# A change to a kernel

A Trainium2 kernel in raw Bass for eight cores. Each change is traced through the code before it is run; then its result is given, and at the end why.

## The inputs

From the reference program:

~~~python
kernel_name = 'mk_xattn_ffn_d2_seqx_r4_240d0e'
~~~

The reference program's inputs, by name, type and shape, before any split over the cores:

~~~text
x: float32 [16, 112, 512]
ctx_1024: float32 [16, 375, 256]
L0_xattn_Wq: float32 [512, 512]
L0_xattn_bq: float32 [512]
L0_xattn_Wk: float32 [256, 512]
L0_xattn_bk: float32 [512]
L0_xattn_Wv: float32 [256, 512]
L0_xattn_bv: float32 [512]
L0_xattn_Wkv_dca: float32 [256, 1024]
L0_xattn_bkv_dca: float32 [1024]
L0_xattn_qn_w: float32 [32]
L0_xattn_qn_b: float32 [32]
L0_xattn_kn_w: float32 [32]
L0_xattn_kn_b: float32 [32]
L0_xattn_kn_dca_w: float32 [32]
L0_xattn_kn_dca_b: float32 [32]
L0_xattn_Wo: float32 [512, 512]
L0_xattn_bo: float32 [512]
L0_ffn_select_weight: float32 [8, 512, 8]
L0_ffn_select_mean_diff: float32 [8, 512]
L0_ffn_imp_center: float32 [8]
L0_ffn_imp_slope: float32 [8]
L0_ffn_lora_update: float32 [8, 512, 8]
L0_ffn_lora_degen: float32 [8, 512, 8]
L0_ffn_bias_w: float32 [8, 512]
L0_ffn_debias_w: float32 [8, 512]
L1_xattn_Wq: float32 [512, 2048]
L1_xattn_Wk: float32 [256, 2048]
L1_xattn_Wv: float32 [256, 2048]
L1_xattn_Wo: float32 [2048, 512]
L1_xattn_gq: float32 [128]
L1_xattn_gk: float32 [128]
L1_ffn_W_router: float32 [512, 8]
L1_ffn_W_gate: float32 [512, 1376]
L1_ffn_W_up: float32 [512, 1376]
L1_ffn_W_down: float32 [1376, 512]
L1_ffn_sA_gate: float32 [512, 8]
L1_ffn_sB_gate: float32 [8, 1376]
L1_ffn_sA_up: float32 [512, 8]
L1_ffn_sB_up: float32 [8, 1376]
L1_ffn_sA_down: float32 [1376, 8]
L1_ffn_sB_down: float32 [8, 512]
L1_ffn_A_gate: float32 [8, 512, 8]
L1_ffn_B_gate: float32 [8, 8, 1376]
L1_ffn_A_up: float32 [8, 512, 8]
L1_ffn_B_up: float32 [8, 8, 1376]
L1_ffn_A_down: float32 [8, 1376, 8]
L1_ffn_B_down: float32 [8, 8, 512]
L1_ffn_expert_bias: float32 [8]
~~~

## The kernel

This version passes the check below. Parts that the changes do not touch are left out, as marked.

~~~python
import concourse.bass as bass
from concourse import mybir
from contextlib import ExitStack
FP32, FP32R = mybir.dt.float32, mybir.dt.float32r
ALU = mybir.AluOpType
ACT = mybir.ActivationFunctionType
AXX = mybir.AxisListType.X
CORES = 8
B, S, D, C = 16 // CORES, 112, 512, 256
KV, ND = 375, 16
NM = KV - ND
P = 128
DT, CT = D // P, C // P
KR = 125
KT = KV // KR
H = 16
G = 4
NG = H // G
HD0 = D // H
HD1 = 128
# ... lines 21 to 46 left out
class TokenNorm:
# ... lines 48 to 58 left out
    def apply(self, dve, b, x, out):
        dve.wait_ge(self.roots, b + 1)
        return dve.tensor_scalar(out, x, self.mean_var[:, 0:1], self.root[:, :], ALU.subtract, ALU.mult)
class AllTokensNorm:
# ... lines 63 to 77 left out
    def apply(self, dve, b, x, out):
        return dve.tensor_scalar(out, x, self.mean_var[:, b, 0:1], self.root[:, bass.ds(b, 1)], ALU.subtract, ALU.mult)
# ... lines 80 to 95 left out
def phase_attention0(nc, A, pre, ident, neg_half, x_all):
# ... lines 97 to 101 left out
    with ExitStack() as ctx:
        sb, bank, sem = tools(nc, ctx, "a0")
        wq, wk, wv = sb("wq", [P, DT, D]), sb("wk", [P, CT, D]), sb("wv", [P, CT, D])
        wd, wo = sb("wd", [P, CT, 2 * D]), sb("wo", [P, DT, D])
# ... lines 106 to 112 left out
        dcaT = sb("dcaT", [P, CT, DR])
# ... lines 114 to 121 left out
        probs, probsT = sb("probs", [S, 4, KV]), sb("probsT", [KR, 2, KT, G, S])
        nmax, sums, rsum = sb("nmax", [S, 4, 2]), sb("sums", [S, 4, 2]), sb("rsum", [S, 4, 2])
        oT = sb("oT", [P, NG, S])
        proj = [bank("proj0"), bank("proj1")]
        tbank = bank("tbank")
        sbank = [bank("s0"), bank("s1")]
        ptbank, obank, wbank = bank("pt"), bank("o"), bank("w")
# ... lines 129 to 138 left out
        pt_out, o_done, xn_ready, x_biased, x_done = (sem(n) for n in ("pt_out", "o_done", "xn_ready", "x_biased", "x_done"))
# ... lines 140 to 148 left out
        def scores_bank(n):
            return (sbank + (proj if n >= TO_PROJ else [wbank, tbank]))[n % 4]
        def chunk_bank(c, b):
            return wbank if b == 0 and c % 2 else tbank
        def values_bank(t, b):
            return proj[t // 2] if b == 0 else wbank if t == 1 else tbank
        def pt_bank(n):
            return tbank if n >= B * H - 2 * G and n % 2 else ptbank
# ... lines 157 to 163 left out
        def _(sp):
# ... lines 165 to 167 left out
            sp.dma_start(wv[:, :, :], A["a0_wv"].rearrange("(t p) n -> p t n", p=P)).then_inc(w_v, 16)
# ... lines 169 to 181 left out
            for b in range(B):
                sp.dma_start(pre.ctx_tok[0][0:S, b, :, :], A["ctx_rows"][0:S, b, :, :]).then_inc(pre.tok_in, 16)
                sp.dma_start(pre.ctx_tok[0][S:KR, b, :, :], A["ctx_rows"][S:KR, b, :, :]).then_inc(pre.tok_in, 16)
# ... lines 185 to 187 left out
        def _(pool):
# ... lines 189 to 225 left out
            for n, ((rows, hi, lo), arrived, g) in enumerate(((pre.wk, pre.wk_in, 0), (pre.wq, pre.wq_in, 0), (pre.wk, pre.wk_in, 1), (pre.wq, pre.wq_in, 1))):
# ... lines 227 to 229 left out
                pool.tensor_tensor(lo[:, g, :, :].bitcast(FP32R), rows[:, g, :, :], hi[:, g, :, :], ALU.subtract).then_inc(kq_steps, 1)
            pool.wait_ge(kq_steps, 8)
        @block.scalar
        def _(act):
# ... lines 234 to 239 left out
            def take_tokens(b):
                act.wait_ge(units, UB * b + TOKENS)
                act.activation(xnT[:, :, :], proj[1][:, 0:DT * S].rearrange("p (t s) -> p t s", t=DT), ACT.Copy).then_inc(unit_a, 1)
            def values(t, b):
                rows = KR if t < KT - 1 else KR - ND
                act.wait_ge(units, UB * b + VALUES[b][t])
                act.activation(vals[0:rows, b, t, :], values_bank(t, b)[0:rows, :], ACT.Copy).then_inc(vals_out, 1)
# ... lines 247 to 252 left out
            def chunk(c, b):
# ... lines 254 to 258 left out
                act.activation(keysT[:, c, NM:KV], kdT[:, c, b * ND:(b + 1) * ND], ACT.Copy).then_inc(keys_ready, 1)
# ... lines 260 to 267 left out
            def probs_out(n):
# ... lines 269 to 271 left out
                act.activation(probsT[:, (n // G) % 2, :, n % G, :], pt_bank(n)[0:KR, 0:KT * S].rearrange("p (t s) -> p t s", t=KT), ACT.Copy).then_inc(pt_out, 1)
# ... lines 273 to 293 left out
            act.activation(kdT[:, :, :], tbank[:, 0:NG * DR].rearrange("p (g s) -> p g s", g=NG), ACT.Identity,
                           bias=db, scale=dw).then_inc(d_kdt, 1)
            act.wait_ge(d_kdt, 1)
            act.activation(keysT[:, :, NM:KV], kdT[:, :, 0:ND], ACT.Copy).then_inc(keys_ready, 1)
# ... lines 298 to 321 left out
        def _(dve):
            link = Links(dve, vlink, 0)
            def centre_weights():
                dve.wait_ge(w_k, 16)
                heads = wk[:, :, :].rearrange("p t (h d) -> p t h d", h=H)
                link(dve.tensor_reduce(nmean[:, 0:CT, :], heads, AXX, ALU.add))
                link(dve.tensor_scalar(nmean[:, 0:CT, :], nmean[:, 0:CT, :], -1.0 / HD0, None, ALU.mult))
                dve.tensor_tensor(heads, heads, nmean[:, 0:CT, :].unsqueeze(3).broadcast_to([P, CT, H, HD0]), ALU.add).then_inc(wk_centred, 1)
                dve.wait_ge(first_in, 32)
                link(dve.tensor_reduce(nmean[:, CT, :], by_head(bk), AXX, ALU.add))
                link(dve.tensor_scalar(nmean[:, CT, :], nmean[:, CT, :], -1.0 / HD0, None, ALU.mult))
                link(dve.tensor_tensor(by_head(bk), by_head(bk), nmean[:, CT, :].unsqueeze(2).broadcast_to([P, H, HD0]), ALU.add))
# ... lines 334 to 348 left out
            def unit(k, b):
                rows = unit_rows[k]
                dve.wait_ge(units, UB * b + (KEYS[k] if k < KT else QUERIES))
                if k < KT:
                    if b:
                        dve.wait_ge(normed, nth(k, b - 1))
                    dve.tensor_tensor(centred_rows(k), proj[k % 2][0:rows, :], bk[0:rows, :], ALU.add).then_inc(unit_v, 1)
                else:
                    if b:
                        dve.wait_ge(d_knt, 1)
                    dve.tensor_tensor(raw[0:rows, :], proj[k % 2][0:rows, :], bq[0:rows, :], ALU.add).then_inc(unit_v, 1)
# ... lines 360 to 366 left out
            def last_keys():
                dve.wait_ge(d_mm, 1)
                dve.wait_ge(centred, 1)
                dve.tensor_tensor(raw_d, sbank[0][0:DR, :], bd[0:DR, 0:D], ALU.add).then_inc(d_raw, 1)
            def last_values():
                dve.wait_ge(d_mm, 2)
                dve.tensor_copy(vd[:, :], sbank[1][0:DR, :]).then_inc(d_raw, 1)
# ... lines 374 to 377 left out
            def o_out(g, n):
                dve.wait_ge(pvs, n + 1)
                dve.tensor_scalar(oT[:, g, :], obank[:, 0:S], value_bias[:, g:g + 1], None, ALU.add).then_inc(o_done, 1)
            def x_out(b):
                dve.wait_ge(wos, b + 1)
                dve.wait_ge(x_biased, b + 1)
                dve.tensor_tensor(x_all[:, b, :], wbank[0:S, :], x_all[:, b, :], ALU.add).then_inc(x_done, 1)
# ... lines 385 to 417 left out
            for b in range(B):
                for h in range(H):
# ... lines 420 to 434 left out
                    if b:
                        if h == 3:
                            o_out(NG - 1, NG * b - 1)
                        if h == 5:
                            x_out(b - 1)
                    if h in HEADS_AT:
                        o_out(HEADS_AT.index(h), NG * b + HEADS_AT.index(h))
# ... lines 442 to 450 left out
            o_out(NG - 1, NG * B - 1)
            x_out(B - 1)
            dve.wait_ge(x_done, B)
        @block.tensor
        def _(pe):
            def tokens(b):
                pe.wait_ge(xn_ready, b + 1)
                pe.wait_ge(unit_v, EB * b + KEYS_OUT[1])
                for t in range(DT):
                    ins = pe.transpose(proj[1][:, t * S:(t + 1) * S], xn[:, t * P:(t + 1) * P], ident[0:S, 0:S])
                ins.then_inc(units, 1)
            def rows_unit(t, b, w, bank_):
                for c in range(CT):
                    ins = pe.matmul(bank_[0:KR, :], ctxT[:, c, b, t * KR:(t + 1) * KR], w[:, c, :], start=c == 0, stop=c == CT - 1)
                ins.then_inc(units, 1)
            def keys(t, b):
# ... lines 467 to 470 left out
                rows_unit(t, b, wk, proj[t % 2])
            def q_unit(b, half):
                if half == 0:
                    pe.wait_ge(unit_a, b + 1)
                for t in range(2 * half, 2 * half + 2):
                    ins = pe.matmul(proj[1][0:S, :], xnT[:, t, :], wq[:, t, :], start=t == 0, stop=t == DT - 1)
                if half:
                    ins.then_inc(units, 1)
            def values(t, b):
# ... lines 480 to 488 left out
                rows_unit(t, b, wv, values_bank(t, b))
            def chunk(c, b):
# ... lines 491 to 496 left out
                bank_ = chunk_bank(c, b)
                for t in range(KT):
                    pe.transpose(bank_[:, t * KR:(t + 1) * KR], kn[:, t, c * P:(c + 1) * P], ident[0:KR, 0:KR])
                pe.transpose(bank_[:, KV:KV + S], qn[:, c * P:(c + 1) * P], ident[0:S, 0:S]).then_inc(trs, 1)
# ... lines 501 to 512 left out
            def pt(n):
                pe.wait_ge(pnorms, n + 1)
                if n:
                    pe.wait_ge(pt_out, n if pt_bank(n) is pt_bank(n - 1) else n - 1)
# ... lines 517 to 519 left out
            def pv(g, b):
                pe.wait_ge(pt_out, b * H + g * G + G)
# ... lines 522 to 526 left out
                for t in range(KT):
                    for j in range(G):
                        ins = pe.matmul(obank[HD0 * j:HD0 * j + HD0, 0:S], vals[:, b, t, (g * G + j) * HD0:(g * G + j + 1) * HD0],
                                        probsT[:, g % 2, t, j, :], start=t == 0, stop=t == KT - 1)
                ins.then_inc(pvs, 1)
            def out(g, b):
                pe.wait_ge(o_done, b * NG + g + 1)
                if g == 0:
                    if b:
                        pe.wait_ge(x_done, b)
# ... lines 537 to 539 left out
                ins = pe.matmul(wbank[0:S, :], oT[:, g, :], wo[:, g, :], start=g == 0, stop=g == NG - 1)
                if g == NG - 1:
                    ins.then_inc(wos, 1)
            keep_warm(pe, ptbank, ident, WARM)
# ... lines 544 to 549 left out
            for half in range(2):
                q_unit(0, half)
            pe.wait_ge(w_d, 32)
            for half in range(2):
                for c in range(CT):
                    ins = pe.matmul(sbank[half][0:DR, :], dcaT[:, c, :], wd[:, c, half * D:(half + 1) * D],
                                    start=c == 0, stop=c == CT - 1)
# ... lines 557 to 566 left out
            for g in range(NG):
                ins = pe.transpose(tbank[:, g * DR:(g + 1) * DR], kn_d[:, g * P:(g + 1) * P], ident[0:DR, 0:DR])
# ... lines 569 to 614 left out
def phase_select_and_attention1(nc, A, pre, ident, neg_half, x_all):
    SCALE = float(HD1) ** -0.5
    W = G * HD1
    TURNS = NG * B
    HEADS, UNITS = TURNS * G, TURNS * G
# ... lines 620 to 623 left out
    order = ([(i, t) for i in range(B) for t in range(KT)] + [(i, KT) for i in range(B)]
             + [(i, t) for i in range(B, TURNS) for t in range(G)])
# ... lines 626 to 628 left out
    STEPS = range(-1, HEADS + G)
    with ExitStack() as ctx:
        sb, bank, sem = tools(nc, ctx, "a1")
# ... lines 632 to 634 left out
        (tok_rows, tok_lo), (ctxT_rows, ctxT_lo) = pre.ctx_tok, pre.ctxT
        ctx_tok, ctxT = (sb("ctx_tok_hi", [KR, B, KT, C]), tok_lo), (sb("ctxT_hi", [P, CT, B, KV]), ctxT_lo)
# ... lines 637 to 643 left out
        with ExitStack() as early:
# ... lines 645 to 653 left out
            mix_s, mixT_s, upd = sbf("mix", [S, B, W2]), sbf("mixT", [W2, B, S]), sbf("upd", [S, B, D])
            snorm = AllTokensNorm(sbf, lambda name: sem(f"f0_{name}"), neg_half)
        wo_rows, wo = sb("wo_loaded", [P, G, D]), split_sb("wo", [P, G, D])
        wv = sb("wv", [P, CT, W])
        probs, probsT = sb("probs", [S, 4, KV]), split_sb("probsT", [KR, KT, G, S])
        nmax, sums, rsum = sb("nmax", [S, 4]), sb("sums", [S, 4]), sb("rsum", [S, 4])
        mixT, oT = sb("mixT", [P, CT, G * S]), split_sb("oT", [P, G, S])
        proj, tbank = [bank("proj0"), bank("proj1")], bank("t")
        sbank, ptbank = [bank("s0"), bank("s1")], bank("pt")
        mbank = [bank("m0"), bank("m1")]
        wv_in, wo_in = sem("wv_in"), sem("wo_in")
        setup_p, setup_v, setup_t = (sem(f"f0_{n}") for n in ("setup_p", "setup_v", "setup_t"))
        xs_ready, xsT_done, xsT_out, ys, y_out, sq_done = (sem(f"f0_{n}") for n in (
            "xs_ready", "xsT_done", "xsT_out", "ys", "y_out", "sq_done"))
        arg_ready, gate_ready, mix_at, mixT_done, mixT_out, upds, upd_out, x_updated = (sem(f"f0_{n}") for n in (
            "arg_ready", "gate_ready", "mix_at", "mixT_done", "mixT_out", "upds", "upd_out", "x_updated"))
        wk_hi, wk_split, wq_hi, wq_split, wo_hi, wo_split, tok_hi, tok_split, ctxT_hi = (sem(n) for n in (
            "wk_hi", "wk_split", "wq_hi", "wq_split", "wo_hi", "wo_split", "tok_hi", "tok_split", "ctxT_hi"))
        ctxT_split = [sem(f"ctxT_split{b}") for b in range(B)]
        units, trs, scores, pts, mixes, heads_out, wos = (sem(n) for n in (
            "units", "trs", "scores", "pts", "mixes", "heads_out", "wos"))
        t_hi, t_out = sem("t_hi"), sem("t_out")
        msqs, with_eps, roots, scaled = (sem(n) for n in ("msqs", "with_eps", "roots", "scaled"))
        maxes, exps, rsums, pnorms, pt_hi, pt_out = (sem(n) for n in ("maxes", "exps", "rsums", "pnorms", "pt_hi", "pt_out"))
        mix0_out, mix1_out, o_hi, o_out, x_done, xn_ready = (sem(n) for n in (
            "mix0_out", "mix1_out", "o_hi", "o_out", "x_done", "xn_ready"))
        gcol_ready, vl, b_split = sem("gcol_ready"), sem("vl"), sem("b_split")
        block = ctx.enter_context(nc.Block())
        def unit_rows(m):
            return S if order[m][1] == KT else KR
# ... lines 684 to 690 stand in the diff
            return slice(i * count // 2, (i + 1) * count // 2)
        def bank_use(m):
            return m if m < TOKENS_AT else m + B
        def turn_use(i):
            return bank_use(max(m for m in range(UNITS) if order[m][0] == i)) + 1
        def first_use(g):
            return g * B * G - LEAD
        def wq_at(g):
            return first_use(g) - 1
        def wo_low(eng, g, i):
            half = half_of(G, i)
            eng.wait_ge(wo_hi, 2 * g + i + 1)
            eng.tensor_tensor(wo[1][:, half, :].bitcast(FP32R), wo_rows[:, half, :], wo[0][:, half, :], ALU.subtract).then_inc(wo_split, 1)
        @block.sync
        def _(sp):
            load_attention1_kq(sp, A, pre, 2, units, B * G)
            for g in range(NG):
                if g == 1:
                    load_attention1_kq(sp, A, pre, 3, units, 2 * B * G)
                if g:
                    sp.wait_ge(wo_split, 2 * g)
                else:
                    sp.wait_ge(x_updated, B)
                sp.dma_start(wo_rows[:, :, :], A["L1_xattn_Wo"].rearrange("(h p) n -> p h n", p=P)[:, g * G:(g + 1) * G, :]).then_inc(wo_in, 16)
                if g:
                    sp.wait_ge(heads_out, g * B)
                sp.dma_start(wv[:, :, :], A["L1_xattn_Wv"].rearrange("(t p) n -> p t n", p=P)[:, :, g * W:(g + 1) * W]).then_inc(wv_in, 16)
# ... lines 718 to 720 left out
        def _(pool):
# ... lines 722 to 733 left out
            for b in range(1, B):
                pool.wait_ge(ctxT_hi, b + 1)
                pool.tensor_tensor(ctxT[1][:, :, b, :].bitcast(FP32R), ctxT_rows[:, :, b, :], ctxT[0][:, :, b, :], ALU.subtract).then_inc(ctxT_split[b], 1)
# ... lines 737 to 740 left out
                pool.tensor_tensor(msq[0:rows, m % 4, :], msq[0:rows, m % 4, :], eps[0:rows, :], ALU.add).then_inc(with_eps, 1)
                pool.wait_ge(with_eps, m + 1)
                pool.tensor_tensor(root[0:rows, m % 4, :], msq[0:rows, m % 4, :], neg_half[0:rows, :].broadcast_to([rows, G]), ALU.pow).then_inc(roots, 1)
            for m in range(FIRST_Q - 1):
                root_of(m)
            tnorm.root_of(pool)
            root_of(FIRST_Q - 1)
            for b in range(B):
                pool.wait_ge(tok_hi, b + 1)
                pool.tensor_tensor(ctx_tok[1][:, b, :, :].bitcast(FP32R), tok_rows[:, b, :, :], ctx_tok[0][:, b, :, :], ALU.subtract).then_inc(tok_split, 1)
            for m in range(FIRST_Q, LEAD):
                root_of(m)
            def adapter_piece(i):
                hi, (rows, lo) = ((pre.b_gate_hi, pre.b_gate), (pre.b_up_hi, pre.b_up))[i // 4]
                its = slice(i % 4 * EX_F // 4, (i % 4 + 1) * EX_F // 4)
                if i == 0:
                    pool.wait_ge(x_updated, B)
                    pool.wait_ge(pre.adapters_in, pre.ADAPTER_LOADS)
                pool.tensor_copy(hi[:, its].bitcast(FP32R), rows[:, its]).then_inc(b_split, 1)
                pool.wait_ge(b_split, 2 * i + 1)
                pool.tensor_tensor(lo[:, its].bitcast(FP32R), rows[:, its], hi[:, its], ALU.subtract).then_inc(b_split, 1)
            for n in STEPS:
                if n >= 0 and n + LEAD < UNITS:
# ... lines 764 to 771 stand in the diff
            def square(m):
                rows = unit_rows(m)
                act.wait_ge(units, m + 1)
                for j in range(G):
                    cols = slice(j * HD1, (j + 1) * HD1)
                    ins = act.activation(squares[0:rows, m % 4, cols], unit_bank(m)[0:rows, cols], ACT.Square, scale=SCALE,
                                         accum_out=msq[0:rows, m % 4, j:j + 1])
                ins.then_inc(msqs, 1)
            def unit_hi(m):
                i, t = order[m]
                act.wait_ge(trs, bank_use(m) + 1)
                if i >= 2:
                    act.wait_ge(scores, (i - 1) * G)
                if t == KT:
                    out, src = qT[0][:, i % 2, :, :], unit_tbank(m)[:, 0:G * S].rearrange("p (h s) -> p h s", h=G)
                    act.activation(out.bitcast(FP32R), src, ACT.Copy, scale=g_col[:, :]).then_inc(t_hi, 1)
                else:
                    out, src = keysT[0][:, i % 2, :, t * KR:(t + 1) * KR], unit_tbank(m)[:, 0:G * KR].rearrange("p (h s) -> p h s", h=G)
                    act.activation(out.bitcast(FP32R), src, ACT.Copy).then_inc(t_hi, 1)
            def exp(n):
                act.wait_ge(maxes, n + 1)
                if n >= 4:
                    act.wait_ge(pts, n - 3)
                act.activation(probs[:, n % 4, :], sbank[n % 2][0:S, 0:KV], ACT.Exp, bias=nmax[:, n % 4:n % 4 + 1],
                               accum_out=sums[:, n % 4:n % 4 + 1]).then_inc(exps, 1)
            def probs_hi(n):
                i = n // G
                act.wait_ge(pts, n + 1)
                if i >= 1:
                    act.wait_ge(mixes, CT * i)
# ... lines 802 to 812 stand in the diff
            def select_tokens(b):
                act.wait_ge(xsT_done, b + 1)
                act.activation(xsT[:, b, :], sbank[b][:, 0:DT * S], ACT.Copy).then_inc(xsT_out, 1)
            def select_squares(b):
                act.activation(sqx[:, b, :], xs[:, b, :], ACT.Square, accum_out=xx[:, b:b + 1]).then_inc(sq_done, 1)
            def select_mix(b):
                act.wait_ge(mixT_done, b + 1)
                act.activation(mixT_s[:, b, :], sbank[b][0:W2, 0:S], ACT.Copy).then_inc(mixT_out, 1)
            for b in range(B):
                act.wait_ge(pre.ctxT_in[b], 16)
                act.activation(ctxT[0][:, :, b, :].bitcast(FP32R), ctxT_rows[:, :, b, :], ACT.Copy).then_inc(ctxT_hi, 1)
            act.wait_ge(pre.sel_in, pre.SEL_LOADS)
            act.activation(mdsq[:, :], pre.md[:, :], ACT.Square, accum_out=md2[:, :]).then_inc(sq_done, 1)
            act.activation(tables[:, 0:1], ident[0:N, 0:1], ACT.Sigmoid)
            for b in range(B):
                select_tokens(b)
            square(0)
            for b in range(B):
                select_squares(b)
            square(1)
            act.wait_ge(arg_ready, 1)
            act.activation(gate[:, :, :], gate[:, :, :], ACT.Sigmoid).then_inc(gate_ready, 1)
            square(2)
# ... lines 836 to 844 left out
            for b in range(B):
                act.activation(ctx_tok[0][:, b, :, :].bitcast(FP32R), tok_rows[:, b, :, :], ACT.Copy).then_inc(tok_hi, 1)
            unit_hi(2)
            for b in range(B):
                act.wait_ge(trs, TOKENS_AT + b + 1)
                act.activation(xnT[0][:, b, :, :].bitcast(FP32R), sbank[b][:, 0:DT * S].rearrange("p (t s) -> p t s", t=DT), ACT.Copy).then_inc(t_hi, 1)
# ... lines 851 to 857 left out
            for n in STEPS:
                if n >= 1 and n + LEAD - 2 < UNITS:
                    unit_hi(n + LEAD - 2)
                if 0 <= n - 1 < HEADS and n % G != 1:
                    probs_hi(n - 1)
                if 0 <= n + 1 < HEADS:
                    exp(n + 1)
                if 0 <= n - 1 < HEADS and n % G == 1:
# ... lines 866 to 872 left out
                for g in range(NG):
                    if g >= 2 and n == first_use(g) - 3:
                        slot_hi(wk, wk_rows, pre.wk_in, g, slice(0, CT), wk_hi)
                    if g >= 2 and n - wq_at(g) in (0, 1):
                        slot_hi(wq, wq_rows, pre.wq_in, g, half_of(DT, n - wq_at(g)), wq_hi)
                    if n - g * B * G in (4, 5):
                        half = half_of(G, n - g * B * G - 4)
# ... lines 880 to 882 left out
                        act.activation(wo[0][:, half, :].bitcast(FP32R), wo_rows[:, half, :], ACT.Copy).then_inc(wo_hi, 1)
        @block.vector
        def _(dve):
            link = Links(dve, vl, 0)
            def slot_lo(w, loaded, hi_done, g, tiles, done):
                dve.wait_ge(*hi_done)
                dve.tensor_tensor(w[1][:, g % 2, tiles, :].bitcast(FP32R), loaded[:, g % 2, tiles, :], w[0][:, g % 2, tiles, :], ALU.subtract).then_inc(done, 1)
            def scale(m):
# ... lines 891 to 894 left out
                dve.tensor_tensor(kn[0:rows, m % 2, :].rearrange("p (h d) -> p h d", h=G),
                                  unit_bank(m)[0:rows, :].rearrange("p (h d) -> p h d", h=G),
                                  root[0:rows, m % 4, :].unsqueeze(2).broadcast_to([rows, G, HD1]), ALU.mult).then_inc(scaled, 1)
            def unit_lo(m):
                i, t = order[m]
                dve.wait_ge(t_hi, bank_use(m) + 1)
                if t == KT:
                    dve.scalar_tensor_tensor(out=qT[1][:, i % 2, :, :].bitcast(FP32R), in0=unit_tbank(m)[:, 0:G * S].rearrange("p (h s) -> p h s", h=G),
                                             scalar=g_col[:, :], in1=qT[0][:, i % 2, :, :], op0=ALU.mult, op1=ALU.subtract).then_inc(t_out, 1)
                else:
                    cols = slice(t * KR, (t + 1) * KR)
                    dve.tensor_tensor(keysT[1][:, i % 2, :, cols].bitcast(FP32R), unit_tbank(m)[:, 0:G * KR].rearrange("p (h s) -> p h s", h=G),
                                      keysT[0][:, i % 2, :, cols], ALU.subtract).then_inc(t_out, 1)
            def max_(n):
                dve.wait_ge(scores, n + 1)
                dve.tensor_reduce(nmax[:, n % 4:n % 4 + 1], sbank[n % 2][0:S, 0:KV], AXX, ALU.max, negate=True).then_inc(maxes, 1)
            def normalise(n):
                dve.wait_ge(exps, n + 1)
                dve.reciprocal(rsum[:, n % 4:n % 4 + 1], sums[:, n % 4:n % 4 + 1]).then_inc(rsums, 1)
                dve.wait_ge(rsums, n + 1)
                dve.tensor_scalar(probs[:, n % 4, :], probs[:, n % 4, :], rsum[:, n % 4:n % 4 + 1], None, ALU.mult).then_inc(pnorms, 1)
            def probs_lo(n):
                dve.wait_ge(pt_hi, n + 1)
                dve.tensor_tensor(probsT[1][:, :, n % G, :].bitcast(FP32R), pt_bank(n)[0:KR, 0:KT * S].rearrange("p (t s) -> p t s", t=KT),
                                  probsT[0][:, :, n % G, :], ALU.subtract).then_inc(pt_out, 1)
# ... lines 920 to 929 stand in the diff
            def setup_products():
                dve.wait_ge(setup_p, 4)
                dve.wait_ge(setup_t, 2)
                dve.tensor_tensor(own_sel[:, :], ptbank[0:N, 0:NR], own[:, :], ALU.mult).then_inc(setup_v, 1)
                dve.tensor_tensor(own_upd[:, :], ptbank[0:N, NR:2 * NR], own[:, :], ALU.mult).then_inc(setup_v, 1)
                dve.wait_ge(sq_done, 1)
                dve.tensor_scalar(md2d[:, :], ident[0:N, 0:N], md2[:, :], None, ALU.mult).then_inc(setup_v, 1)
            def setup_rows():
                dve.wait_ge(setup_t, 3)
                dve.wait_ge(setup_p, N + 5)
                link(dve.tensor_copy(c_sel[:, :], ptbank[:, 0:NR]))
                link(dve.tensor_copy(c_upd[:, :], ptbank[:, NR:2 * NR]))
                link(dve.tensor_copy(c_md2[:, :], ptbank[:, 2 * NR:W1]))
            per_sel = [S, B, N]
            def gate_arguments():
                dve.wait_ge(y_out, B)
                dve.wait_ge(sq_done, B + 1)
                link(dve.tensor_tensor(z[:, :, :], y[:, :, 0:NR], c_sel[0:S, :].unsqueeze(1).broadcast_to([S, B, NR]), ALU.subtract))
                link(dve.tensor_tensor(z[:, :, :], z[:, :, :], z[:, :, :], ALU.mult))
                link(dve.tensor_reduce(score_s[:, :, :].rearrange("p b n -> p (b n)"), z[:, :, :].rearrange("p b (n r) -> p (b n) r", r=R), AXX, ALU.add))
                link(dve.scalar_tensor_tensor(out=nrm[:, :, :], in0=y[:, :, 2 * NR:W1], scalar=-2.0, in1=c_md2[0:S, :].unsqueeze(1).broadcast_to(per_sel),
                                              op0=ALU.mult, op1=ALU.add))
                link(dve.tensor_tensor(nrm[:, :, :], nrm[:, :, :], xx[:, :].unsqueeze(2).broadcast_to(per_sel), ALU.add))
                link(dve.reciprocal(nrm[:, :, :], nrm[:, :, :]))
                link(dve.tensor_tensor(score_s[:, :, :], score_s[:, :, :], nrm[:, :, :], ALU.mult))
                link(dve.tensor_tensor(gate[:, :, :], score_s[:, :, :], pre.centre[0:S, :].unsqueeze(1).broadcast_to(per_sel), ALU.subtract))
                dve.tensor_tensor(gate[:, :, :], gate[:, :, :], pre.slope[0:S, :].unsqueeze(1).broadcast_to(per_sel), ALU.mult).then_inc(arg_ready, 1)
                link(dve.tensor_tensor(z[:, :, :], y[:, :, NR:2 * NR], c_upd[0:S, :].unsqueeze(1).broadcast_to([S, B, NR]), ALU.subtract))
# ... lines 958 to 964 left out
            def update(b):
                dve.wait_ge(upds, b + 1)
                dve.scalar_tensor_tensor(out=upd[:, b, :], in0=xs[:, b, :], scalar=rest[:, b:b + 1], in1=sbank[b][0:S, :],
# ... lines 968 to 972 left out
            dve.tensor_tensor(ctxT[1][:, :, 0, :].bitcast(FP32R), ctxT_rows[:, :, 0, :], ctxT[0][:, :, 0, :], ALU.subtract).then_inc(ctxT_split[0], 1)
# ... lines 974 to 978 left out
            for b in range(B):
                dve.wait_ge(ys, b + 1)
                dve.tensor_copy(y[:, b, :], sbank[b][0:S, 0:W1]).then_inc(y_out, 1)
# ... lines 982 to 997 left out
            for b in range(B):
                dve.wait_ge(t_hi, TOKENS_AT + b + 1)
                dve.tensor_tensor(xnT[1][:, b, :, :].bitcast(FP32R), sbank[b][:, 0:DT * S].rearrange("p (t s) -> p t s", t=DT), xnT[0][:, b, :, :],
                                  ALU.subtract).then_inc(t_out, 1)
# ... lines 1002 to 1016 left out
            for n in STEPS:
                if 0 <= n + 1 < HEADS:
                    max_(n + 1)
                if n == 0:
                    scale(FIRST_Q + 1)
                if 0 <= n < HEADS - 1:
                    normalise(n)
                if n >= 1 and n + LEAD - 1 < UNITS:
                    scale(n + LEAD - 1)
                if n >= 1 and n + LEAD - 2 < UNITS:
                    unit_lo(n + LEAD - 2)
                if 0 <= n - 1 < HEADS - 1:
                    probs_lo(n - 1)
                if n >= 5 and n % G == 1:
                    mix0(n // G - 1)
                if n == HEADS - 2:
                    normalise(n + 1)
                if n >= 6 and n % G == 2:
                    heads_lo(n // G - 1)
                if n == HEADS - 1:
                    probs_lo(n)
                if n >= 8 and n % G == 0 or n == HEADS + G - 1:
                    x_out((n + 1) // G - 2)
                for g in range(NG):
                    if g >= 2 and n == first_use(g) - 2:
# ... lines 1042 to 1048 stand in the diff
        def _(pe):
            def product(out, pairs, begun=False, more=False):
                parts = [(a[i].bitcast(FP32R), b[j].bitcast(FP32R)) for a, b in pairs for i, j in ((0, 0), (0, 1), (1, 0))]
                for k, (a, b) in enumerate(parts):
                    ins = pe.matmul(out, a, b, start=k == 0 and not begun, stop=k == len(parts) - 1 and not more)
                return ins
            def unit(m):
                i, t = order[m]
                g, b = i // B, i % B
                if m >= 4:
                    pe.wait_ge(scaled, m - 1 if m >= LEAD + 2 else m - 3)
                if t == KT:
                    if b == 0 and g >= 2:
                        pe.wait_ge(wq_split, 2 * (g - 1))
                    if g == 0:
                        pe.wait_ge(t_out, TOKENS_AT + b + 1)
                    pairs = [([x[:, b, k, :] for x in xnT], [w[:, g % 2, k, :] for w in wq]) for k in range(DT)]
                else:
                    if b == 0 and t == 0 and g >= 2:
                        pe.wait_ge(wk_split, g - 1)
                    if g == 0 and t == 0:
                        pe.wait_ge(ctxT_split[b], 1)
                    pairs = [([c[:, k, b, t * KR:(t + 1) * KR] for c in ctxT], [w[:, g % 2, k, :] for w in wk]) for k in range(CT)]
                product(unit_bank(m)[0:unit_rows(m), :], pairs).then_inc(units, 1)
            def unit_T(m):
                rows = unit_rows(m)
                pe.wait_ge(scaled, m + 1)
                if m >= 2:
                    pe.wait_ge(t_out, bank_use(m - 2 if m <= FIRST_Q else m - 1) + 1)
                for j in range(G):
                    ins = pe.transpose(unit_tbank(m)[:, j * rows:(j + 1) * rows], kn[0:rows, m % 2, j * P:(j + 1) * P], ident[0:rows, 0:rows])
                ins.then_inc(trs, 1)
            def score(n):
                i, j = n // G, n % G
                if n >= 2:
                    pe.wait_ge(exps, n - 1)
                if j == 0:
                    pe.wait_ge(t_out, turn_use(i))
                product(sbank[n % 2][0:S, 0:KE], [([q[:, i % 2, j, :] for q in qT], [k[:, i % 2, j, :] for k in keysT])]).then_inc(scores, 1)
# ... lines 1088 to 1094 stand in the diff
            def mix(i):
                pe.wait_ge(pt_out, i * G + G)
                if i:
# ... lines 1098 to 1108 stand in the diff
                pe.wait_ge(mix1_out, i + 1)
# ... lines 1110 to 1117 stand in the diff
                g = i // B
                if half == 0:
# ... lines 1120 to 1125 stand in the diff
                    ins.then_inc(wos, 1)
            def setup_products():
                for t in range(DT):
                    ins = pe.matmul(ptbank[0:N, 0:NR], pre.w1[:, t, 2 * NR:W1], pre.w1[:, t, 0:NR], start=t == 0, stop=t == DT - 1)
                ins.then_inc(setup_t, 1)
                for t in range(DT):
                    ins = pe.matmul(ptbank[0:N, NR:2 * NR], pre.dbT[:, t, :], pre.w1[:, t, NR:2 * NR], start=t == 0, stop=t == DT - 1)
                ins.then_inc(setup_t, 1)
            def setup_rows():
                pe.wait_ge(setup_v, 3)
                pe.wait_ge(setup_p, N + 5)
                pe.matmul(ptbank[:, 0:NR], ones[:, :], own_sel[:, :], start=True, stop=True)
                pe.matmul(ptbank[:, NR:2 * NR], ones[:, :], own_upd[:, :], start=True, stop=True)
                pe.matmul(ptbank[:, 2 * NR:W1], ones[:, :], md2d[:, :], start=True, stop=True).then_inc(setup_t, 1)
            def select_products(b):
                pe.wait_ge(xsT_out, b + 1)
                for t in range(DT):
                    ins = pe.matmul(sbank[b][0:S, 0:W1], xsT[:, b, t * S:(t + 1) * S], pre.w1[:, t, :], start=t == 0, stop=t == DT - 1)
                ins.then_inc(ys, 1)
            pe.wait_ge(pre.sel_in, pre.SEL_LOADS)
            setup_products()
            keep_warm(pe, mbank[0], ident, WARM)
            unit(0)
            for b in range(B):
                pe.wait_ge(xs_ready, b + 1)
                for t in range(DT):
                    ins = pe.transpose(sbank[b][:, t * S:(t + 1) * S], xs[:, b, t * P:(t + 1) * P], ident[0:S, 0:S])
# ... lines 1153 to 1162 left out
            for b in range(B):
                pe.transpose(sbank[b][0:W2, 0:S], mix_s[:, b, :], ident[0:S, 0:S]).then_inc(mixT_done, 1)
            unit_T(1)
            for b in range(B):
                pe.wait_ge(mixT_out, b + 1)
                pe.matmul(sbank[b][0:S, :], mixT_s[:, b, :], pre.w2[:, :], start=True, stop=True).then_inc(upds, 1)
            unit(5)
            pe.wait_ge(t_out, 1)
            keep_warm(pe, tbank, ident, 14)
            unit_T(2)
            for b in range(B):
                pe.wait_ge(xn_ready, b + 1)
                for t in range(DT):
                    ins = pe.transpose(sbank[b][:, t * S:(t + 1) * S], xn[:, b, t * P:(t + 1) * P], ident[0:S, 0:S])
# ... lines 1177 to 1184 left out
            for n in STEPS:
                if 0 <= n + 1 < HEADS:
                    score(n + 1)
                if n in (2, 3):
                    keep_warm(pe, mbank[1], ident, 4)
                if n >= 1 and n + LEAD - 2 < UNITS:
                    unit_T(n + LEAD - 2)
                if 0 <= n - 1 < HEADS - 1:
                    pt(n - 1)
                if n == HEADS - 1:
# ... lines 1195 to 1203 left out
                if n >= 8 and n % G == 0 or n == HEADS + G - 1:
                    out((n + 1) // G - 2, 1)
def phase_experts(nc, A, pre, ident, neg_half, x_all, out):
# ... lines 1207 to 1211 left out
    with ExitStack() as ctx:
        sb, bank, sem = tools(nc, ctx, "f1")
# ... lines 1214 to 1249 left out
        def cols_of(c):
            return slice(c * P, c * P + rows_of(c))
# ... lines 1252 to 1264 left out
        def _(pool):
# ... lines 1266 to 1270 left out
            for n, (rows, (hi, lo)) in enumerate(((pre.a_gate[0], a_gate), (pre.a_up[0], a_up))):
                pool.tensor_copy(hi[:, :, :].bitcast(FP32R), rows[:, :, :]).then_inc(adapters_split, 1)
                pool.wait_ge(adapters_split, 2 * n + 1)
                pool.tensor_tensor(lo[:, :, :].bitcast(FP32R), rows[:, :, :], hi[:, :, :], ALU.subtract).then_inc(adapters_split, 1)
            pool.wait_ge(w_at, 1)
            for n, (rows, chunks) in enumerate(((P, slice(0, FC - 1)), (FR, slice(FC - 1, FC)))):
                pool.tensor_copy(a_down[0][0:rows, chunks, :].bitcast(FP32R), pre.a_down[0][0:rows, chunks, :]).then_inc(adapters_split, 1)
                pool.wait_ge(adapters_split, A_READY + 2 * n + 1)
                pool.tensor_tensor(a_down[1][0:rows, chunks, :].bitcast(FP32R), pre.a_down[0][0:rows, chunks, :], a_down[0][0:rows, chunks, :],
                                   ALU.subtract).then_inc(adapters_split, 1)
            pool.tensor_copy(b_down[0][:, :].bitcast(FP32R), pre.b_down[0][:, :]).then_inc(adapters_split, 1)
            pool.wait_ge(adapters_split, DOWN_READY - 1)
            pool.tensor_tensor(b_down[1][:, :].bitcast(FP32R), pre.b_down[0][:, :], b_down[0][:, :], ALU.subtract).then_inc(adapters_split, 1)
        @block.scalar
        def _(act):
            def weights_hi(c):
                for hi, rows in ((gate_hi, gate_rows), (up_hi, up_rows)):
                    act.activation(hi_of(hi, c).bitcast(FP32R), rows[:, :, cols_of(c)], ACT.Copy).then_inc(gu_hi, 1)
            def down_hi(c):
                rows = rows_of(c)
                act.activation(w_down[0][0:rows, c, :].bitcast(FP32R), down_rows[0:rows, c, :], ACT.Copy).then_inc(d_hi, 1)
# ... lines 1292 to 1294 left out
            for b in range(B):
                act.wait_ge(xT_done, b + 1)
                act.activation(xnT[0][:, :, b * S:(b + 1) * S].bitcast(FP32R), tokens_T(b), ACT.Copy).then_inc(xT_hi, 1)
            for b in range(B):
                act.wait_ge(xT_split, b + 1)
                act.activation(xs[:, :, b * S:(b + 1) * S], tokens_T(b), ACT.Copy).then_inc(xs_out, 1)
# ... lines 1301 to 1307 left out
            act.activation(wexpT[:, :], tb[0][0:L, 0:T], ACT.Copy).then_inc(wT_out, 1)
            weights_hi(3)
            act.wait_ge(l_down, 32)
            for c in range(FC):
# ... lines 1312 to 1320 left out
                act.activation(hT[0][0:rows, c, :].bitcast(FP32R), h[0:rows, c % 2, :], ACT.Copy).then_inc(h_hi, 1)
        @block.tensor
        def _(pe):
            def product(out_, pairs, begun=False, more=False):
                parts = [(a[i].bitcast(FP32R), b[j].bitcast(FP32R)) for a, b in pairs for i, j in ((0, 0), (0, 1), (1, 0))]
                for k, (a, b) in enumerate(parts):
                    ins = pe.matmul(out_, a, b, start=k == 0 and not begun, stop=k == len(parts) - 1 and not more)
                return ins
            def base_half(c, i):
# ... lines 1330 to 1334 left out
                product(dst[c % BANKS][0:rows, 0:T], [((hi_of(hi, c)[:, t, :], lo[:, t, cols_of(c)]), [x[:, t, :] for x in xnT]) for t in range(DT)], more=True)
# ... lines 1336 to 1338 left out
            def adapters(c):
# ... lines 1340 to 1342 left out
                for dst, b_, u_, done in ((gb, b_gate, ug, gates), (ub, b_up, uu, ups)):
                    product(dst[c % BANKS][0:rows, 0:T], [([x[:, cols_of(c)] for x in b_], [x[:, :] for x in u_])], begun=True).then_inc(done, 1)
# ... lines 1345 to 1363 left out
            for k, a in enumerate((a_gate, a_up)):
                product(tb[k][0:L, LORA:LORA + T], [([w[:, t, :] for w in a], [x[:, t, :] for x in xnT]) for t in range(DT)]).then_inc(uls, 1)
# ... lines 1366 to 1376 left out
            for c in range(FC):
                rows = rows_of(c)
                pe.wait_ge(h_split, c + 1)
                ins = product(tb[0][0:L, 0:T], [([w[0:rows, c, :] for w in a_down], [x[0:rows, c, :] for x in hT])], begun=c > 0, more=c < FC - 1)
            ins.then_inc(vs, 1)
            pe.wait_ge(d_split, FC)
            for b in range(B):
                cols = slice(b * S, (b + 1) * S)
                product(gb[b][0:S, :], [([x[0:rows_of(c), c, cols] for x in hT], [w[0:rows_of(c), c, :] for w in w_down]) for c in range(FC)], more=True)
                if b == 0:
                    pe.wait_ge(v_ready, 3)
                product(gb[b][0:S, :], [([x[:, cols] for x in vT], [w[:, :] for w in b_down])], begun=True).then_inc(outs, 1)
        @block.vector
        def _(dve):
            link = Links(dve, vl, 0)
            def weights_lo(c):
                for i, (hi, lo, rows) in enumerate(((gate_hi, gate_lo, gate_rows), (up_hi, up_lo, up_rows))):
                    dve.wait_ge(gu_hi, 2 * c + i + 1)
                    dve.tensor_tensor(lo[:, :, cols_of(c)].bitcast(FP32R), rows[:, :, cols_of(c)], hi_of(hi, c), ALU.subtract).then_inc(gu_split, 1)
            def down_lo(c):
                rows = rows_of(c)
                dve.wait_ge(d_hi, c + 1)
                dve.tensor_tensor(w_down[1][0:rows, c, :].bitcast(FP32R), down_rows[0:rows, c, :], w_down[0][0:rows, c, :], ALU.subtract).then_inc(d_split, 1)
# ... lines 1400 to 1404 left out
            for b in range(B):
                cols = slice(b * S, (b + 1) * S)
                dve.wait_ge(xT_hi, b + 1)
                dve.tensor_tensor(xnT[1][:, :, cols].bitcast(FP32R), tokens_T(b), xnT[0][:, :, cols], ALU.subtract).then_inc(xT_split, 1)
# ... lines 1409 to 1433 left out
            for k, u_ in enumerate((ug, uu)):
                dve.tensor_copy(u_[0][:, :].bitcast(FP32R), scaled[:, k, :]).then_inc(us_out, 1)
            dve.wait_ge(us_out, 4)
            for k, u_ in enumerate((ug, uu)):
                dve.tensor_tensor(u_[1][:, :].bitcast(FP32R), scaled[:, k, :], u_[0][:, :], ALU.subtract).then_inc(us_out, 1)
            weights_lo(3)
            for c in range(FC):
# ... lines 1441 to 1452 left out
                dve.tensor_tensor(hT[1][0:rows, c, :].bitcast(FP32R), h[0:rows, c % 2, :], hT[0][0:rows, c, :], ALU.subtract).then_inc(h_split, 1)
# ... lines 1454 to 1458 left out
            dve.tensor_tensor(vT[1][:, :].bitcast(FP32R), scaled[:, 2, :], vT[0][:, :], ALU.subtract).then_inc(v_ready, 1)
# ... lines 1460 to 1462 left out
class Prefetched:
    SEL_LOADS = 16 * 6
    ADAPTER_LOADS = 16 * 9
    def __init__(self, nc, ctx):
# ... lines 1467 to 1471 left out
        W = G * HD1
# ... lines 1473 to 1504 left out
        self.wk, self.wq = slots("wk", [P, 2, CT, W]), slots("wq", [P, 2, DT, W])
        self.ctxT, self.ctx_tok = in_place("ctxT", [P, CT, B, KV], sbk), in_place("ctx_tok", [KR, B, KT, C], sbk)
# ... lines 1507 to 1516 left out
def load_attention1_kq(sp, A, pre, g, units, needed):
    u, cols = g % 2, slice(g * G * HD1, (g + 1) * G * HD1)
    if needed:
        sp.wait_ge(units, needed)
    sp.dma_start(pre.wk[0][:, u, :, :], A["L1_xattn_Wk"].rearrange("(t p) n -> p t n", p=P)[:, :, cols]).then_inc(pre.wk_in[u], 16)
    sp.dma_start(pre.wq[0][:, u, :, :], A["L1_xattn_Wq"].rearrange("(t p) n -> p t n", p=P)[:, :, cols]).then_inc(pre.wq_in[u], 16)
# ... lines 1523 to 1547 left out
def laid_out(inputs):
# ... lines 1549 to 1574 left out
    split = {"x": a["x"].reshape(CORES, B, S, D),
             "ctx_rows": ctx.reshape(CORES, B, KT, KR, C).transpose(0, 3, 1, 2, 4),
             "dcaT": ctx[:, :, NM:].reshape(CORES, DR, CT, P).transpose(0, 3, 2, 1),
             "ctxT": ctx.reshape(CORES, B, KV, CT, P).transpose(0, 4, 3, 1, 2)}
# ... lines 1579 to 1592 left out
~~~

## The check

Each version is built for the chip and then run in the instruction-level simulator with its race detector on. The run must end, and the outputs must be finite and agree with the reference within bounds. A version can fail by a data race, a semaphore race, a deadlock, NaN or inf, wrong values, a read of memory that it has not written, or a refusal by the build. The simulator fills memory that was never written with NaN and refuses most reads of bytes that still belong to an earlier tile.

## Change 1, to the kernel above

~~~diff
--- before.py
+++ after.py
@@ -684,7 +684,14 @@
         def unit_bank(m):
             return (proj + mbank)[m % 4] if m < LEAD else proj[m % 2]
         def pt_bank(n):
-            return ptbank if n < HEADS - 1 else sbank[n % 2 - 1]
+            return sbank[n % 2 - 1] if n == HEADS - 1 else tbank if n >= HEADS - G and n % 2 else ptbank
+        LAST, HALF = TURNS - 1, G // 2 * S
+        def heads_bank(i, j):
+            return (mbank[0], j) if i < LAST or j < G // 2 else (proj[0], j - G // 2)
+        def heads_parts(i):
+            if i < LAST:
+                return ((slice(0, G), mbank[0][:, 0:G * S]),)
+            return ((slice(0, G // 2), mbank[0][:, 0:HALF]), (slice(G // 2, G), proj[0][:, 0:HALF]))
         def unit_tbank(m):
             return ptbank if m < FIRST_Q and m % 2 else tbank
         def half_of(count, i):
@@ -764,8 +771,6 @@
                     root_of(n + LEAD)
                 if 8 <= n < 16:
                     adapter_piece(n - 8)
-            for i in range(2):
-                wo_low(pool, NG - 1, i)
             pool.wait_ge(b_split, 16)
         @block.scalar
         def _(act):
@@ -802,11 +807,13 @@
                 act.activation(probsT[0][:, :, n % G, :].bitcast(FP32R), pt_bank(n)[0:KR, 0:KT * S].rearrange("p (t s) -> p t s", t=KT),
                                ACT.Copy).then_inc(pt_hi, 1)
             def mix1(i):
+                cols = G * S if i < LAST else HALF
                 act.wait_ge(mixes, CT * i + 2)
-                act.activation(mixT[:, 1, :], mbank[1][:, 0:G * S], ACT.Copy).then_inc(mix1_out, 1)
+                act.activation(mixT[:, 1, 0:cols], mbank[1][:, 0:cols], ACT.Copy).then_inc(mix1_out, 1)
             def heads_hi(i):
-                act.wait_ge(heads_out, i + 1)
-                act.activation(oT[0][:, :, :].bitcast(FP32R), mbank[0][:, 0:G * S].rearrange("p (h s) -> p h s", h=G), ACT.Copy).then_inc(o_hi, 1)
+                for half, (heads, src) in enumerate(heads_parts(i)):
+                    act.wait_ge(heads_out, i + half + 1)
+                    act.activation(oT[0][:, heads, :].bitcast(FP32R), src.rearrange("p (h s) -> p h s", s=S), ACT.Copy).then_inc(o_hi, 1)
             def slot_hi(w, loaded, arrived, g, tiles, done):
                 act.wait_ge(arrived[g % 2], 16 * (g // 2) + 16)
                 act.activation(w[0][:, g % 2, tiles, :].bitcast(FP32R), loaded[:, g % 2, tiles, :], ACT.Copy).then_inc(done, 1)
@@ -920,10 +927,14 @@
             def mix0(i):
                 dve.wait_ge(mixes, CT * i + 1)
                 dve.tensor_copy(mixT[:, 0, :], mbank[0][:, 0:G * S]).then_inc(mix0_out, 1)
+                if i == LAST:
+                    dve.wait_ge(mixes, CT * i + 3)
+                    dve.tensor_copy(mixT[:, 1, HALF:], proj[1][:, 0:HALF]).then_inc(mix0_out, 1)
             def heads_lo(i):
-                dve.wait_ge(o_hi, i + 1)
-                dve.tensor_tensor(oT[1][:, :, :].bitcast(FP32R), mbank[0][:, 0:G * S].rearrange("p (h s) -> p h s", h=G), oT[0][:, :, :],
-                                  ALU.subtract).then_inc(o_out, 1)
+                for half, (heads, src) in enumerate(heads_parts(i)):
+                    dve.wait_ge(o_hi, i + half + 1)
+                    dve.tensor_tensor(oT[1][:, heads, :].bitcast(FP32R), src.rearrange("p (h s) -> p h s", s=S), oT[0][:, heads, :],
+                                      ALU.subtract).then_inc(o_out, 1)
             def x_out(i):
                 dve.wait_ge(wos, i + 1)
                 dve.tensor_tensor(x_all[:, i % B, :], mbank[1][0:S, :], x_all[:, i % B, :], ALU.add).then_inc(x_done, 1)
@@ -1042,7 +1053,7 @@
                         slot_lo(wk, wk_rows, (wk_hi, g - 1), g, slice(0, CT), wk_split)
                     if g >= 2 and n - wq_at(g) in (1, 2):
                         slot_lo(wq, wq_rows, (wq_hi, 2 * (g - 2) + n - wq_at(g)), g, half_of(DT, n - wq_at(g) - 1), wq_split)
-                    if g < NG - 1 and n - g * B * G in (5, 6):
+                    if n - g * B * G in (5, 6):
                         wo_low(dve, g, n - g * B * G - 5)
             dve.wait_ge(x_done, TURNS)
         @block.tensor
@@ -1088,7 +1099,7 @@
             def pt(n):
                 pe.wait_ge(pnorms, n + 1)
                 if 0 < n < HEADS - 1:
-                    pe.wait_ge(pt_out, n)
+                    pe.wait_ge(pt_out, n if n <= HEADS - G else n - 1)
                 for t in range(KT):
                     ins = pe.transpose(pt_bank(n)[0:KR, t * S:(t + 1) * S], probs[:, n % 4, t * KR:(t + 1) * KR], ident[0:S, 0:S])
                 ins.then_inc(pts, 1)
@@ -1098,11 +1109,18 @@
                     pe.wait_ge(o_out, i)
                 if i < B:
                     pe.wait_ge(tok_split, i + 1)
-                for c in range(CT):
-                    if c and i:
-                        pe.wait_ge(x_done, i)
-                    product(mbank[c][:, 0:G * S], [([x[:, i % B, t, c * P:(c + 1) * P] for x in ctx_tok],
-                                                   [p[:, t, :, :].rearrange("p g s -> p (g s)") for p in probsT]) for t in range(KT)]).then_inc(mixes, 1)
+                def mixed(bank_, c, heads):
+                    width = (heads.stop - heads.start) * S
+                    product(bank_[:, 0:width], [([x[:, i % B, t, c * P:(c + 1) * P] for x in ctx_tok],
+                                                 [p[:, t, heads, :].rearrange("p g s -> p (g s)") for p in probsT]) for t in range(KT)]).then_inc(mixes, 1)
+                mixed(mbank[0], 0, slice(0, G))
+                if i:
+                    pe.wait_ge(x_done, i)
+                if i < LAST:
+                    mixed(mbank[1], 1, slice(0, G))
+                else:
+                    mixed(mbank[1], 1, slice(0, G // 2))
+                    mixed(proj[1], 1, slice(G // 2, G))
             def head_values(i):
                 g = i // B
                 pe.wait_ge(mix0_out, i + 1)
@@ -1110,8 +1128,12 @@
                 if i % B == 0:
                     pe.wait_ge(wv_in, 16 * g + 16)
                 for j in range(G):
+                    if i == LAST and j == G // 2:
+                        ins.then_inc(heads_out, 1)
+                        pe.wait_ge(mix0_out, i + 2)
+                    bank_, k = heads_bank(i, j)
                     for c in range(CT):
-                        ins = pe.matmul(mbank[0][:, j * S:(j + 1) * S], wv[:, c, j * HD1:(j + 1) * HD1],
+                        ins = pe.matmul(bank_[:, k * S:(k + 1) * S], wv[:, c, j * HD1:(j + 1) * HD1],
                                         mixT[:, c, j * S:(j + 1) * S], start=c == 0, stop=c == CT - 1)
                 ins.then_inc(heads_out, 1)
             def out(i, half):
@@ -1120,6 +1142,8 @@
                     pe.wait_ge(o_out, i + 1)
                     if i % B == 0:
                         pe.wait_ge(wo_split, 2 * g + 2)
+                if i == LAST and half:
+                    pe.wait_ge(o_out, i + 2)
                 for j in range(half * G // 2, (half + 1) * G // 2):
                     ins = product(mbank[1][0:S, :], [([o[:, j, :] for o in oT], [w[:, j, :] for w in wo])], begun=j > 0, more=j < G - 1)
                 if half:
~~~

### Trace

1. Hunks in order.
 - `pt_bank` gains tbank for odd late heads. `LAST`, `HALF`, `heads_bank` and `heads_parts` are new.
 - Pool loses `wo_low(pool, NG - 1, i)`.
 - ACT `mix1` narrows for the last turn, and `heads_hi` runs in parts (o_hi).
 - DVE `mix0` gains a second copy (mix0_out), and `heads_lo` runs in parts (o_out).
 - DVE takes `wo_low` for every g.
 - PE `pt` changes its wait on pt_out.
 - PE `mix` splits c=1 over mbank[1] and proj[1] on the last turn (mixes).
 - PE `head_values` splits over mbank[0] and proj[0] (heads_out).
 - PE `out` gains a wait on o_out.

2. Constants. B=2, G=4, NG=4, KT=3, S=112. TURNS=8, and HEADS=UNITS=32. LAST=7, HALF=224. STEPS runs from -1 to 35. `order` has 6+2+24=32 entries. All new names are defined in the enclosing function from names that exist there.

3. `pt_bank`. n=27 gives ptbank, 28 ptbank, 29 tbank, 30 ptbank, and 31 `sbank[0]` as before. Is tbank free at pt(29)? Its last unit user is unit_T(31), read by `unit_hi(31)` and then `unit_lo(31)`. score(28) has j=0 and runs `pe.wait_ge(t_out, turn_use(7))`. The last unit of turn 7 is m=31, so the value is bank_use(31)+1 = 33+1 = 34, which is every t_out increment (32 units plus 2 token copies). PE issues score(28) at n=27 and pt(29) at n=30. The DVE increment itself follows `t_hi`, so ACT's read is finished too. That line frees tbank.

4. The wait in `pt`. For n=28 it is pt_out>=28: heads 0..27 are evacuated, and ptbank is free of 27. For n=29 it is again 28, and the target is tbank, so DVE or ACT reading ptbank for head 28 meets no PE write. For n=30 it is 29: head 28 has left ptbank, because `probs_lo(28)` incremented after `pt_hi`. Head 29 may still be read from tbank while PE writes ptbank, which is another bank. pt(31) takes no pt_out wait; sbank[0] last held score 30, and `pnorms`>=32 follows exp(31), which stands behind exp(30) on ACT. `pts` still rises one per head in PE order.

5. probsT reuse. `probs_hi(n)` for turn 7 waits `mixes` >= CT*7 = 14. Turns 0 to 6 give two each, 14 in all. The extra increment appears only in turn 7 (15, 16, 17), so no earlier wait can be met by it.

6. `mix(7)`. It waits pt_out>=32 and o_out>=7. Each of turns 0..6 has one part, so o_out=7 means `heads_lo(6)` is done and mbank[0] is free. `mixed(mbank[0], 0, slice(0, 4))` has width 448, inside 512, and mixes becomes 15. Then x_done>=7 frees mbank[1] from `x_out(6)`; a 224-wide product raises mixes to 16. The 224-wide product into proj[1] raises it to 17.
 Is proj[1] idle? Its last unit is 31 (`proj[m % 2]`). unit_T(31) waited scaled>=32, so DVE's `scale(31)` has read it. ACT's `square(31)` feeds msq, which root_of uses before scale; the lines tying roots to msqs and scale to roots are left out. Independently of them, ACT issues `square(31)` before `unit_hi(31)`, which score(28)'s wait on t_out covers.
 The slice `p[:, t, heads, :]` is contiguous over g, so the rearrange is legal, and operands keep their FP32R views.

7. `mix0(7)` and `mix1(7)`. DVE waits mixes>=15, copies mbank[0] to `mixT[:, 0, :]`, and mix0_out becomes 8. It then waits CT*7+3=17, copies `proj[1][:, 0:HALF]` to `mixT[:, 1, HALF:]` (224 columns on both sides), and mix0_out becomes 9. ACT waits mixes>=16 and copies mbank[1][:, 0:224] to columns 0:224; mix1_out becomes 8. The halves are disjoint.
 Does the new DVE write collide with ACT's earlier write of those columns, `mix1(6)`, or PE's read in head_values(6)? PE's `pe.wait_ge(mix1_out, 7)` preceded head_values(6). mix(7) follows it through o_out>=7, and matmuls complete in order per the Trainium skill's tensor page, so mixes>=17 orders both. ACT reading mbank[1] while PE fills proj[1] touches different banks.

8. `head_values(7)`. It waits mix0_out>=8 and mix1_out>=8. j=0,1 go to `mbank[0]` columns 0..223, after DVE has read that bank. They read mixT columns 0..223 of both c, written by the first mix0 copy and mix1. At j=2 the last matmul of j=1 gets `heads_out` → 8; PE waits mix0_out>=9, then writes proj[0] with k=0,1. Columns 224..447 for c=1 come from the second copy. The final increment gives 9. `ins` is bound before j=2, and no instruction gets two increments. SP's largest wait on heads_out is g*B=6, untouched.

9. `heads_hi(7)`, `heads_lo(7)`. ACT waits 8, reads mbank[0], o_hi=8; then waits 9, reads proj[0], o_hi=9. DVE follows with o_hi>=8 and 9, giving o_out 8 and 9. PE writes proj[0] while ACT or DVE reads mbank[0]: separate banks, as the Trainium skill's PSUM page requires of concurrent engines. For i<7 the single part has four heads and the wait is i+1, as the old line. Overwriting oT is safe: mix(7) needed x_done>=7, hence wos>=7, so out(6) has finished reading.

10. `out(7, ·)`. Half 0 waits o_out>=8 and reads oT heads 0,1. Half 1 waits 9 and reads heads 2,3. mbank[1] was released by mix1_out>=8. Accumulation over j keeps start only at j=0, and nothing printed writes mbank[1] between the halves; the step lines 1195 to 1203 are left out.

11. Moved `wo_low`. With g=3 DVE runs it at n=29 and 30, waiting wo_hi>=7 and 8, which ACT raises at n=28 and 29. Could this stop DVE for ever? ACT needs wo_in; SP loads after wo_split>=6, raised by DVE at n=21, 22, and after nothing later for wo_rows. The guard ACT uses before overwriting wo is left out, but any wos count there concerns turn 5, whose second half PE issues at n=28, and DVE's inputs to it (heads_lo(5), n=26) come earlier. The g=2 call has the same place relative to its turns. DVE at n=30 runs heads_lo(6) before wo_low, so out(6,0) gets o_out>=7 and then wo_split>=8. wo_split now has a single incrementing engine, and all eight counts still come.

12. Tail cycles. DVE mix0(7) at n=33 follows x_out(6) at n=32, which mix(7) needs. heads_lo(7) at n=34 needs head_values(7), which needs mix0_out=9 from n=33. x_out(7) at n=35 is last. No wait points backwards. Pool's closing b_split wait remains. All operands are PSUM reads by ACT or DVE into SBUF, one PSUM input each.

13. Weighing. No fault was found. The riskiest new access is the product into proj[1] and the head values into proj[0], closed by `pe.wait_ge(scaled, m + 1)` in unit_T(31); next is tbank, closed by score(28)'s wait on t_out. The residue is the unseen step order. The forecast is a pass.

Verdict before the run: it passes the check (chance of passing: 90 in 100).

### Result

The version passed the check.

## Why change 1 passed

A near version failed with a data race:

~~~text
PsumBankConflict: PSUM bank conflict (core 0): PE WRITE(a1_pt) and the earlier Activation READ(a1_pt) both use PSUM bank 5, partitions 0-31, and nothing orders them: the earlier instruction is Activation instruction #401 and engine PE is only synchronized with Activation instructions through #400.
Prior Instruction I-2103 : ACT Activation wait:S[a1_mixes]>=12 out=[dt.float32r@a1_probsT_hi_set+336:[[1344, 125], [448, 3], [1, 112]]] in=[dt.float32@a1_pt_set:[[512, 125], [1, 336]], 0, 1, 0] func=ActivationFunctionType.Copy  update:S[a1_pt_hi]++1
[cut]
~~~

From that version to this one:

~~~diff
--- before.py
+++ after.py
@@ -1100,5 +1100,5 @@
                 pe.wait_ge(pnorms, n + 1)
                 if 0 < n < HEADS - 1:
-                    pe.wait_ge(pt_out, n if n < HEADS - G else n - 1)
+                    pe.wait_ge(pt_out, n if n <= HEADS - G else n - 1)
                 for t in range(KT):
                     ins = pe.transpose(pt_bank(n)[0:KR, t * S:(t + 1) * S], probs[:, n % 4, t * KR:(t + 1) * KR], ident[0:S, 0:S])
~~~

The easiest place to break is the switch to two alternating banks at head 28. In `pt_bank`, heads 27 and 28 both use ptbank: 27 is below HEADS - G = 28, and 28 is even. Only from head 29 do neighbours use different banks. So pt(28) still needs head 27 evacuated, and `n if n <= HEADS - G else n - 1` makes it wait for pt_out >= 28.

The near version's `n < HEADS - G` gave pt(28) a wait of only 27, which covers head 26. Its message fits: the ACT read of a1_pt writes probsT at offset 336 = 3·112, so n % G is 3. It waits for a1_mixes >= 12, so the turn is 6. That is `probs_hi(27)`. The PE instruction is cut off; it is likely a transpose of pt(28). The pnorms wait does not help: `exp(28)` is issued before `probs_hi(27)` on ACT, and `normalise(28)` before `probs_lo(27)` on DVE.

The rule is the message's and the Trainium skill's PSUM page's: two engines on one bank and quadrant must be ordered. From head 29 a wait of n - 1 suffices, since the previous head is in another bank. On a chip, not run.

The trace in hindsight. The forecast was right. Step 4 decided it: pt(28) waits for pt_out >= 28, so ptbank is free of head 27, while 29 and 30 need only 28 and 29 because the banks alternate. The near version's message confirms that boundary; step 13 ranked proj[1] and tbank as riskier. Step 6 rested partly on left-out lines for square, root and scale, and said so. Steps 10 and 11 left the PE step order and the guard on wo open. The pass settles these doubts for the simulator only.

To carry over. When a single PSUM bank becomes two alternating ones from some index on, work out the bank of the first index and of the one before it, and relax the wait only where those two banks differ.
